# A change to a kernel

A Trainium2 kernel in raw Bass. Each change is traced through the code before it is run; then its result is given, and at the end why.

## The inputs

From the reference program:

~~~python
kernel_name = 'mk_adaln_d1_jaxref_r4_b06c38'
~~~

The reference program's inputs, by name, type and shape:

~~~text
L0_attn_x: float32 [1, 2048, 512]
L0_attn_w_qkv: float32 [512, 1536]
L0_attn_b_qkv: float32 [1536]
L0_attn_w_out: float32 [512, 512]
L0_attn_b_out: float32 [512]
L0_ffn_gate_up_packed: int32 [2816, 64]
L0_ffn_gate_up_scales: float16 [4, 2816]
L0_ffn_down_packed: int32 [512, 176]
L0_ffn_down_scales: float16 [11, 512]
L0_c: float32 [1, 512]
L0_wmod: float32 [512, 3072]
~~~

## The kernel

This version passes the check below. Parts that the changes do not touch are left out, as marked.

~~~python
from contextlib import ExitStack
import concourse.bass as bass
from concourse import mybir
P = 128
S, D, H = 2048, 512, 16
HD = D // H
KT = D // P
C = 512
TC = C // P
NC = S // C
ST = S // P
HG = P // HD
NG = H // HG
NI = 1408
IT = NI // P
GU = 2 * NI
WG = 16
NIB = 8
DN = IT * D // NG
PC = GU + DN
# ... lines 21 to 27 left out
F16, BF16, I32 = mybir.dt.float16, mybir.dt.bfloat16, mybir.dt.int32
# ... lines 29 to 31 left out
def phase_a(nc, io, keep):
    QK = 2 * KT
    QS = 4
    with ExitStack() as ctx:
        def sb(name, shape, dt=F32):
            return ctx.enter_context(nc.sbuf_tensor(name, shape, dt))
        def sem(name):
            return ctx.enter_context(nc.semaphore(name))
# ... lines 40 to 56 left out
        h_hi = sb("h_hi_a", [P, 2, KT, C], F32R)
        h_lo = sb("h_lo_a", [P, 2, KT, C], F32R)
# ... lines 59 to 102 left out
        def _(sp):
            for started in (*qk_out, *v_out):
                sp.sem_inc(started, 1)
            def load_x(i):
                sp.dma_start(xs[:, :, :], io["x"][bass.ds(i * C, C), :]
                             .rearrange("(t p) d -> p t d", p=P)).then_inc(x_loaded, 16)
            for t in range(TC):
                sp.dma_start(xs[:, t, :], io["x"][t * P:(t + 1) * P, :]).then_inc(x0_loaded[t], 16)
# ... lines 111 to 152 left out
        def _(act):
            act.sem_inc(qk_evac, 2)
            act.sem_inc(ht_done, 1)
            act.dma_start(c_row[:, :], io["c"].partition_broadcast(P)).then_inc(small_loaded, 16)
            act.dma_start(bias_qk[:, :], io["bias_qk"]).then_inc(small_loaded, 16)
            act.dma_start(bias_v[:, :], io["bias_v"].partition_broadcast(P)).then_inc(small_loaded, 16)
# ... lines 159 to 188 left out
            def chunk(i, more):
                for n in range(QK):
# ... lines 191 to 197 left out
                    nc.scalar.activation(qf[:, n % 2, :], qk_ps[n % 2][:, :], ACT.Identity,
                                         bias=bias_qk[:, n:n + 1],
                                         scale=HD ** -0.5 if n < KT else 1.0).then_inc(qk_evac, 1)
# ... lines 201 to 209 left out
        def _(dve):
            dve.sem_inc(v_evac, 2)
            dve.sem_inc(h_lo_done, 1)
            dve.sem_inc(qk_lo_done, 1)
            def statistics(i, t):
# ... lines 215 to 220 left out
                dve.sem_inc(stats_seen, 1)
                nc.vector.bn_aggr(mv[:, t, :], stats[:, t, :]).then_inc(mv_done, 1)
            def normalize(i):
                dve.wait_ge(sd_done, i + 1)
                nc.vector.reciprocal(rstd[:, 1, :], rstd[:, 0, :]).then_inc(rstd_done, 1)
                dve.wait_ge(rstd_done, i + 1)
                dve.wait_ge(tp_done, i * KT + 1)
                for t in range(TC):
                    nc.vector.tensor_scalar(xn[:, t, :], xs[:, t, :], mv[:, t, 0:1], rstd[:, 1, t:t + 1],
                                            ALU.subtract, ALU.mult).then_inc(xn_done, 1)
            def split_h(i, tiles=range(KT)):
# ... lines 232 to 234 left out
                for f in tiles:
                    dve.wait_ge(ht_done, i * KT + f + 2)
                    nc.vector.tensor_copy(h_hi[:, i % 2, f, :], ht[:, f, :]).then_inc(h_hi_done, 1)
# ... lines 238 to 245 left out
            def modulation(n):
                m = MOD_ORDER[n]
                dve.wait_ge(mod_loaded[n % 2], 16 * (n // 2) + 16)
                for f in range(KT):
# ... lines 250 to 252 left out
                    last = nc.vector.scalar_tensor_tensor(
                        out=mod_junk[:, :], in0=mod_w[:, n % 2, f, :], scalar=1.0, in1=c_row[:, :],
                        op0=ALU.mult, op1=ALU.mult, accum_out=mods[:, m, f:f + 1]).then_inc(clamp_step, 1)
# ... lines 256 to 273 left out
                else:
                    nc.vector.tensor_scalar(mods[:, m, :], mods[:, m, :], 1.0, None, ALU.mult).then_inc(mod_done, 1)
# ... lines 276 to 318 left out
        def _(pe):
            pe.sem_inc(tp_done, 1)
            pe.sem_inc(qk_ready, 1)
            pe.sem_inc(v_ready, 1)
# ... lines 323 to 330 left out
            def project(i, kind, n):
# ... lines 332 to 337 left out
                for f in range(KT):
                    if (kind, n) == UNITS[0]:
                        pe.wait_ge(h_lo_done, i * KT + f + 2)
                    if kind == "qk":
                        cols = slice(n * P, (n + 1) * P)
                        parts = [(w_hi[:, f, cols], h_hi[:, i % 2, f, :]), (w_lo[:, f, cols], h_hi[:, i % 2, f, :]),
                                 (w_hi[:, f, cols], h_lo[:, i % 2, f, :])]
                        out = qk_ps[n % 2]
                    else:
                        rows = slice(n * P, (n + 1) * P)
                        wv = slice(2 * D, 3 * D)
                        parts = [(h_hi[:, i % 2, f, rows], w_hi[:, f, wv]), (h_hi[:, i % 2, f, rows], w_lo[:, f, wv]),
# ... lines 350 to 364 left out
def attention_and_feed_forward(nc, io, keep):
    BR, XR, PR = 3, 3, 3
    STRIPS = [slice(n * HD, (n + 1) * HD) for n in range(P // HD)]
    ROWM = 3 * HD
    PIECES = 6
    PW = PC // PIECES
    DOWN_PIECES = DN // PW
    STEPS = [TC * (c + 1) for c in range(NC)]
    NSTEP = sum(STEPS)
    ROUND = [(g, c, k) for g in range(NG) for c in range(NC) for k in range(STEPS[c])]
    START = {(g, c): ROUND.index((g, c, 0)) for g in range(NG) for c in range(NC)}
    LAST = NG - 1
    def units(g, c):
        return [(g, c, t, j, b) for t in range(TC) for j in range(HG) for b in range(c + 1)]
    UNIT = [x for g in range(NG) for c in range(NC) for x in units(g, c)]
    AHEAD = 44
    PLAN = [[] for _ in ROUND]
    ROWS_AT = [[] for _ in ROUND]
    for g in range(NG):
        todo = [x for x in UNIT[AHEAD:] if x[0] == g]
        first, end = (0, START[0, 3] - 3) if g == 0 else (START[g - 1, 3] - 2, START[g, 3] - 2)
        for n, x in enumerate(todo):
            at = first + n * (end - first) // len(todo)
            PLAN[at].append(x)
            if x[2:] == (TC - 1, HG - 1, x[1]):
                ROWS_AT[at + 1].append(x[:2])
                assert at + 1 < START[x[:2]]
    ROW_ORDER = [(0, 0)] + [x for at in ROWS_AT for x in at]
    assert UNIT[len(units(0, 0)) - 1] == units(0, 0)[-1]
    PIECE_ORDER = [(2 * u + s, p) for u in range(NG // 2)
# ... lines 395 to 397 left out
    PIECES_AT = [[] for _ in ROUND]
    for n in range(NPIECE // 2):
        PIECES_AT[START[0, 3] + 5 * n if n < 8 else START[1, 3] + 4 * (n - 8)].append(n)
        PIECES_AT[START[2, 0] + 2 + 7 * n // 2].append(NPIECE // 2 + n)
    GATES_AT = START[1, 0]
    WO_AT = {START[LAST, 1] + 2 * k: k for k in range(KT)}
    BIAS_AT = START[LAST, 2] + 2
    SPLIT_AT = {START[LAST, 3] - 1: 0, START[LAST, 3]: 1}
    FRONT_AT = {START[LAST, 3] + 1 + 3 * t: t for t in range(TC)}
# ... lines 407 to 412 stand in the diff
        return (t + 1) * P if b == c else C
    LAG = 2
# ... lines 415 to 427 left out
    with ExitStack() as ctx:
        def sb(name, offset, shape, dt=F32):
            return nc.alloc_sbuf_tensor_at(name, shape, dt, offset=HOME + offset)
        def sem(name):
            return ctx.enter_context(nc.semaphore(name))
        q_st = [sb("q_st0", 0, [P, HG, S], F16), sb("q_st1", 69632, [P, HG, S], F16)]
        k_st = [sb("k_st0", 187008, [P, HG, S], F16), sb("k_st1", 86016, [P, HG, S], F16)]
        v_g = [sb("v_g0", 16384, [P, ST, P]), sb("v_g1", 102400, [P, ST, P])]
        w_gu_all = sb("w_gu", 24576, [P, KT * GU], F16)
        w_dn_all = sb("w_dn", 47104, [P, IT * D], F32R)
        prob = sb("prob", 110592, [P, PR, HG, C])
# ... lines 439 to 449 stand in the diff
        row_max = sb("row_max", 209792, [P, TC * HG])
        max16 = sb("max16", 209856, [P, TC * HG], F16)
        ones = sb("ones", 209888, [P, HD])
        shift = sb("shift", 210016, [P, 1], I32)
        full_scale = sb("full_scale", 210048, [P, 1], F16)
        sc16 = sb("sc16", 210080, [P, GU // P * KT], F16)
        sc = sb("sc", 210272, [P, GU // P * KT])
        eps = sb("eps_c", 210624, [P, 2])
        stats = sb("stats_c", 210656, [P, TC, 6])
        mv = sb("mv_c", 210752, [P, TC, 2])
# ... lines 460 to 465 stand in the diff
        xy = sb("xy", 16384, [P, KT, C])
# ... lines 467 to 474 stand in the diff
        h1 = sb("h1", 108544, [P, 2, C])
        h1_hi = sb("h1_hi", 112640, [P, HB, C], F32R)
# ... lines 477 to 482 left out
        def banks(*names):
            with ExitStack() as stack:
                return [stack.enter_context(nc.psum_tensor(name, [P, C], F32)) for name in names]
# ... lines 486 to 492 left out
        q_loaded = [sem(f"q_loaded{s}") for s in range(2)]
        k_loaded = [sem(f"k_loaded{s}") for s in range(2)]
        v_loaded = [sem(f"v_loaded{s}") for s in range(2)]
        packed_loaded = [sem(f"packed_loaded{n}") for n in range(2)]
        shift_loaded = sem("shift_loaded")
        wo_loaded = sem("wo_loaded")
        wo_split = sem("wo_split")
# ... lines 500 to 510 left out
        sc_ready = sem("sc_ready")
        rows_read = sem("rows_read")
        prob_ready = sem("prob_ready")
# ... lines 514 to 526 stand in the diff
        decoded = sem("decoded")
        scales_loaded = sem("scales_loaded")
        b_loaded = sem("b_loaded")
# ... lines 530 to 541 left out
        x1_done = sem("x1_done")
# ... lines 543 to 585 left out
        def _(sp):
            sp.dma_start(shift[:, :], io["shifts"]).then_inc(shift_loaded, 16)
            for cols, loaded in ((slice(0, C), first_loaded[0]), (slice(C, 2 * C), first_loaded[1]),
                                 (slice(2 * C, S), rest_loaded)):
                for stack, tile, parts in ((k_st[0], KT, (0, 1, 0)), (q_st[0], 0, (0, 0, 1))):
                    for n, part in enumerate(parts):
                        sp.dma_start(stack[n * HD:(n + 1) * HD, :, cols],
                                     io["qk_parts"][tile, part].rearrange("(j d) s -> d j s", j=HG)[:, :, cols])\
                          .then_inc(loaded, 16)
                if loaded is first_loaded[1]:
                    for s in range(2):
                        sp.dma_start(k_st[s][ROWM:ROWM + 1, :, :], io["minus_unit"]).then_inc(units_loaded, 16)
            sp.dma_start(v_g[0][:, :, :], io["v_rows"][:, 0:P].rearrange("(t p) d -> p t d", p=P))\
              .then_inc(v_loaded[0], 16)
            sp.dma_start(io["gate_row"].rearrange("g (f p) -> p g f", p=P), keep["gates"][:, :, :],
                         allow_slow_non_contiguous=True).then_inc(gates_sent, 16)
            sp.dma_start(gab[:, :], io["b_out"].partition_broadcast(P)).then_inc(b_loaded, 16)
            sp.dma_start(sc16[:, :], io["scales"]).then_inc(scales_loaded, 16)
# ... lines 604 to 627 stand in the diff
            def load_x(i):
                sp.dma_start(x1_rows(i, 0, TC), io["x"][bass.ds(i * C, C), :]
                             .rearrange("(t p) d -> p t d", p=P)).then_inc(x_loaded, 16)
            def tail(i, last=False):
                for t in range(TC):
# ... lines 633 to 636 left out
                    sp.dma_start(io["out"][bass.ds(i * C + t * P, P), :], ht[:, t, :]).then_inc(out_sent, 16)
            def chunk(i, first, last):
                if not last:
                    sp.wait_ge(tp_done, i * KT + KT)
                    sp.wait_ge(y_loaded, i * 16 + 16)
                    sp.sem_inc(xy_free, 1)
                    load_y(i + 1)
                if not first:
                    tail(i - 1)
                if not last:
                    sp.wait_ge(x_loaded, i * 16 + 16)
                    sp.sem_inc(x_free, 1)
                    load_x(i + 1)
# ... lines 650 to 658 stand in the diff
            with sp.Fori(1, NC - 1) as i:
                chunk(i, False, False)
            chunk(NC - 1, False, True)
            tail(NC - 1, True)
# ... lines 663 to 669 stand in the diff
            nc.gpsimd.memset(eps[:, 0:1], EPS).then_inc(consts_c, 1)
            nc.gpsimd.memset(eps[:, 1:2], RMS_EPS).then_inc(consts_c, 1)
            nc.gpsimd.memset(full_scale[:, :], 2.0 ** 14).then_inc(full_scale_set, 1)
            pool.wait_ge(full_scale_set, 1)
            def values(n):
                return code[:, n % 2, :].bitcast(F16).rearrange("p (w h) -> p w h", h=2)[:, :, 1]
            def down_count(n):
                return n // (2 * PIECES) * (2 * DOWN_PIECES) + n % (2 * PIECES)
            def unpack(n):
                g, p = PIECE_ORDER[n]
                pool.wait_ge(masked, n + 1)
                nc.gpsimd.tensor_tensor(w_gu_all[:, g * GU + p * PW:g * GU + (p + 1) * PW], values(n),
                                        full_scale[:, :].to_broadcast([P, PW]), ALU.mult).then_inc(decoded, 1)
            def unpack_down(n):
                g, p = PIECE_ORDER[n]
                at = g * DN + p * PW - GU
                d = down_count(n)
                pool.wait_ge(scale_loaded, 16 * d + 16)
                pool.wait_ge(masked, n + 1)
                nc.gpsimd.tensor_tensor(down_val[:, :], values(n), down_scale[:, :], ALU.mult).then_inc(decoded, 1)
                pool.wait_ge(decoded, n + 3)
                if d + 1 < NG * DOWN_PIECES:
                    load_scale(d + 1)
                high = w_dn_all[:, at:at + PW]
                nc.gpsimd.tensor_copy(high, down_val[:, :]).then_inc(down_hi_done, 1)
# ... lines 695 to 697 left out
                nc.gpsimd.tensor_tensor(down_lo[:, :], down_val[:, :], high.bitcast(F32),
                                        ALU.subtract).then_inc(down_lo_done, 1)
                pool.wait_ge(down_lo_done, d + 2)
                pool.dma_start(io["w_dn_lo"][:, at:at + PW], down_lo[:, :]).then_inc(down_out, 16)
            def load_scale(d):
# ... lines 703 to 716 stand in the diff
                    .then_inc(y_out, 16)
            def gate_out_weights(k):
                if k == 0:
                    pool.wait_ge(wo_loaded, 16)
                    pool.wait_ge(gates_loaded, 16)
                nc.gpsimd.tensor_tensor(wo_stage[:, k, :], wo_stage[:, k, :], gate_rows[:, 0, :], ALU.mult)\
                  .then_inc(wo_split, 1)
                pool.wait_ge(wo_split, 3 * k + 1)
                nc.gpsimd.tensor_copy(wo_hi[:, k, :], wo_stage[:, k, :]).then_inc(wo_split, 1)
                pool.wait_ge(wo_split, 3 * k + 2)
                nc.gpsimd.tensor_tensor(wo_lo[:, k, :], wo_stage[:, k, :], wo_hi[:, k, :].bitcast(F32),
                                        ALU.subtract).then_inc(wo_split, 1)
# ... lines 729 to 734 left out
            def hidden(i, o):
                pool.wait_ge(silu_done, i * IT + o + 1)
                pool.wait_ge(d_read, i * ND + DB + d_place(o, 1, KT - 1) + 1)
                nc.gpsimd.tensor_tensor(h1[:, o % 2, :], h1[:, o % 2, :], gu[:, o % 2, 1, :], ALU.mult)\
# ... lines 739 to 742 left out
                                        ALU.subtract).then_inc(h1_lo_done, 1)
            def finish(i, tiles=range(TC)):
# ... lines 745 to 750 stand in the diff
                        hidden(i, o - 1)
                        low(i, o - 1)
                    if not first and o == 3:
                        finish(i - 1)
# ... lines 755 to 767 stand in the diff
                        load_piece(n + 2)
                    if n % (2 * PIECES) < 2 * DOWN_PIECES:
# ... lines 770 to 776 left out
            pool.wait_ge(step_done, NG * NSTEP + NSTEP + PR)
            pool.wait_ge(down_out, 16 * NG * DOWN_PIECES)
            for (a, b), loaded in zip(LO_PARTS, lo_loaded):
                pool.dma_start(w_dn_lo[:, a:b, :], io["w_dn_lo"].rearrange("p (t o) -> p t o", t=IT)[:, a:b, :])\
                  .then_inc(loaded, 16)
# ... lines 782 to 787 left out
        def _(act):
            act.sem_inc(prob_ready, 1)
            act.sem_inc(y_copied, 1)
            act.sem_inc(sums_copied, 1)
            act.sem_inc(a_read, 1)
            entry = [0]
            def rows(g, c):
                act.wait_ge(sc_ready, entry[0] + 1)
                for j in range(HG):
                    nc.scalar.copy(q_st[g % 2][ROWM:ROWM + 1, j, c * C:(c + 1) * C],
                                   sc_ps[entry[0] % BR][j * HD:j * HD + 1, :]).then_inc(rows_read, 1)
                entry[0] += 1
            def exponentials(at, g, c, k):
                for j in range(HG):
                    act.wait_ge(sc_ready, entry[0] + 1)
                    if j == 0:
                        act.wait_ge(step_done, at + NSTEP + 1)
                    nc.scalar.activation(prob[:, at % PR, j, lo(c, k):C], sc_ps[entry[0] % BR][:, lo(c, k):C],
                                         ACT.Exp).then_inc(prob_ready, 1)
                    entry[0] += 1
# ... lines 808 to 816 stand in the diff
                nc.scalar.activation(rstd[:, 0, :], mv[:, :, 1], ACT.Sqrt, bias=eps[:, 0:1]).then_inc(sd_done, 1)
            def modulate(i, f):
# ... lines 819 to 855 left out
            def chunk(i, first, last):
                if not first:
# ... lines 858 to 860 left out
                for o in range(IT + 1):
# ... lines 862 to 873 left out
                    if (o, 1) in TAIL_AT and not first:
# ... lines 875 to 877 left out
                    if (o, 1) in TP_AT and not last:
                        if TP_AT[o, 1] == 0 and not first:
# ... lines 880 to 886 left out
            for at, (g, c, k) in enumerate(ROUND):
                exponentials(at, g, c, k)
                if k == 0 and at:
                    copy_out(*ROUND[at - 1][:2])
# ... lines 891 to 895 left out
            copy_out(LAST, NC - 1)
# ... lines 897 to 910 left out
                                     scale=DOWN_SCALE ** 2 / D).then_inc(rms_done, 1)
        @block.vector
# ... lines 913 to 920 stand in the diff
            dve.wait_ge(shift_loaded, 16)
# ... lines 922 to 933 stand in the diff
                for g, c, t, j, b in todo:
                    n = unit[0]
                    dve.wait_ge(mx_ready, n + 1)
                    nc.vector.reduce_max(max_part[:, t * HG + j, b:b + 1], mx_ps[n % XR][:, 0:bank_width(c, t, b)], X)\
                      .then_inc(mx_free, 1)
                    unit[0] += 1
                    if (t, j, b) == (TC - 1, HG - 1, c):
                        dve.wait_ge(mx_free, n + 1 + MX0 + XR)
                        nc.vector.reduce_max(row_max[:, :], max_part[:, :, 0:c + 1], X).then_inc(row_max_done, 1)
                        chunks[0] += 1
# ... lines 944 to 960 stand in the diff
                dve.wait_ge(scales_loaded, 16)
                nc.vector.tensor_tensor(gab[:, :], gab[:, :], gate_rows[:, 0, :], ALU.mult).then_inc(gab_done, 1)
                nc.vector.tensor_scalar(gate_rows[:, 1, :], gate_rows[:, 1, :], DOWN_SCALE, None, ALU.mult)\
                  .then_inc(gate_scaled, 1)
                nc.vector.tensor_copy(sc[:, :], sc16[:, :]).then_inc(scaled, 1)
            def split_y(i, t):
# ... lines 967 to 969 left out
                cols = slice(t * P, (t + 1) * P)
                nc.vector.tensor_copy(y_hi[:, t % 2, :, :], xy[:, :, cols]).then_inc(y_hi_done, 1)
                dve.wait_ge(y_hi_done, i * TC + t + 1)
                nc.vector.tensor_tensor(y_lo[:, t % 2, :, :], xy[:, :, cols], y_hi[:, t % 2, :, :].bitcast(F32),
                                        ALU.subtract).then_inc(y_lo_done, 1)
            def residual(i, t):
                dve.wait_ge(prod_ready, i * TC + t + 2)
                dve.wait_ge(bias_added, i * TC + t + 1)
                nc.vector.tensor_tensor(row_tile(i, t), row_tile(i, t), front_bank(i, t)[:, :], ALU.add)\
                  .then_inc(x1_done, 1)
            def statistics(i, t):
                dve.wait_ge(x1_done, i * TC + t + 2)
                dve.sem_inc(rows_seen, 1)
                nc.vector.bn_stats(stats[:, t, :], row_tile(i, t)).then_inc(stats_done, 1)
                dve.wait_ge(stats_done, i * TC + t + 1)
                dve.sem_inc(rows_seen, 1)
                nc.vector.bn_aggr(mv[:, t, :], stats[:, t, :]).then_inc(mv_done, 1)
            def normalize(i):
                dve.wait_ge(sd_done, i + 1)
                nc.vector.reciprocal(rstd[:, 1, :], rstd[:, 0, :]).then_inc(rstd_done, 1)
                dve.wait_ge(rstd_done, i + 1)
                dve.wait_ge(y_lo_done, i * TC + TC)
                for t in range(TC):
                    nc.vector.tensor_scalar(xy[:, t, :], row_tile(i, t), mv[:, t, 0:1], rstd[:, 1, t:t + 1],
                                            ALU.subtract, ALU.mult).then_inc(xn_done, 1)
            def split_h(i):
                for f in range(KT):
                    dve.wait_ge(ht_done, i * KT + f + 1)
                    nc.vector.tensor_copy(h_hi[:, f, :], ht[:, f, :]).then_inc(h_hi_done, 1)
                    dve.wait_ge(h_hi_done, i * KT + f + 1)
                    nc.vector.tensor_tensor(h_lo[:, f, :], ht[:, f, :], h_hi[:, f, :],
                                            ALU.subtract).then_inc(h_lo_done, 1)
            def add_group(i, o, s, k):
# ... lines 1003 to 1008 left out
                nc.vector.scalar_tensor_tensor(out=gu[:, o % 2, s, :], in0=d_ps[n % DB][:, :],
                                               scalar=sc_gu[:, s * IT + o, k:k + 1], in1=gu[:, o % 2, s, :],
                                               op0=ALU.mult, op1=ALU.add).then_inc(d_read, 1)
# ... lines 1012 to 1015 left out
            def tail_norm(i, tiles):
                if 0 in tiles:
                    dve.wait_ge(rms_done, i + 1)
                    nc.vector.reciprocal(rms[:, 1, :], rms[:, 0, :]).then_inc(rms_inv, 1)
                    dve.wait_ge(rms_inv, i + 1)
                for t in tiles:
                    nc.vector.scalar_tensor_tensor(out=ht[:, t, :], in0=ht[:, t, :], scalar=rms[:, 1, t:t + 1],
                                                   in1=gate_rows[:, 1, :], op0=ALU.mult, op1=ALU.mult)\
                      .then_inc(normed, 1)
            def hidden_last(i, o):
                dve.wait_ge(silu_done, i * IT + o + 1)
                dve.wait_ge(d_read, i * ND + DB + d_place(o, 1, KT - 1) + 1)
                nc.vector.tensor_tensor(h1[:, o % 2, :], h1[:, o % 2, :], gu[:, o % 2, 1, :], ALU.mult)\
# ... lines 1029 to 1032 left out
            def rows_last(i):
                dve.wait_ge(out_sent, i * (16 * TC))
                for t in range(TC):
                    dve.wait_ge(rms_done, i + t + 1)
                    nc.vector.reciprocal(rms[:, 1, t:t + 1], rms[:, 0, t:t + 1]).then_inc(rms_inv, 1)
                    dve.wait_ge(rms_inv, i + t + 1)
                    nc.vector.scalar_tensor_tensor(out=ht[:, t, :], in0=acc_ps[t][:, :], scalar=rms[:, 1, t:t + 1],
                                                   in1=gate_rows[:, 1, :], op0=ALU.mult, op1=ALU.mult)\
# ... lines 1041 to 1044 left out
            def chunk(i, first, last):
                if not first:
                    acc_out(i - 1)
                for o in range(IT):
                    for k in range(1, KT):
                        for s in range(2):
                            add_group(i, o, s, k)
                        if not first and (o, k) == (3, 1):
                            tail_norm(i - 1, (2, 3))
                        if not last:
                            place = o * (KT - 1) + k - 1
                            for (tile, slot), t in PROD_AT.items():
# ... lines 1057 to 1061 left out
                                if after == 2 and t + 2 < TC:
                                    split_y(i + 1, t + 2)
                            if o == 3 and k < KT - 1:
# ... lines 1065 to 1072 stand in the diff
                    split_h(i + 1)
            maxima(UNIT[:AHEAD])
            for at in range(len(ROUND)):
# ... lines 1076 to 1079 left out
                    split_y(0, SPLIT_AT[at])
                for part in range(KT):
# ... lines 1082 to 1089 stand in the diff
                    t = FRONT_AT[at]
                    if t + 2 < TC:
# ... lines 1092 to 1104 left out
        def _(pe):
            pe.sem_inc(step_done, NSTEP + PR)
            pe.sem_inc(prod_ready, 1)
            unit, exps, copies = [0], [0], [0]
            readers = []
            def unit_scores(x):
# ... lines 1111 to 1116 left out
                for m, strip in enumerate(STRIPS):
                    last = nc.tensor.matmul(mx_ps[bank][strip, 0:w], q_st[s][0:ROWM, j, q0 + m * HD:q0 + (m + 1) * HD],
                                            k_st[s][0:ROWM, j, b * C:b * C + w], start=True, stop=(b < c),
                                            tile_position=(0, m * HD))
                if b == c:
                    for m, strip in enumerate(STRIPS):
                        last = nc.tensor.matmul(mx_ps[bank][strip, w - P:w], keep["identb"][:, strip],
                                                keep["mask_qk"][:, :], start=False, stop=True, tile_position=(0, m * HD))
# ... lines 1125 to 1129 left out
            def maxima(todo):
                for x in todo:
# ... lines 1132 to 1134 left out
                    if g and x[1:] == (0, 0, 0, 0):
                        pe.wait_ge(q_loaded[g % 2], 48 * ((g - 1) // 2 + 1))
                        pe.wait_ge(k_loaded[g % 2], 48 * ((g - 1) // 2 + 1))
# ... lines 1138 to 1150 left out
            def scores(g, c, k, heads):
                a, s = lo(c, k), g % 2
                for j in heads:
                    bank = sc_ps[len(readers) % BR]
                    wait_free()
                    if k == 0 and j == 0:
                        pe.wait_ge(rows_read, HG * (ROW_ORDER.index((g, c)) + 1))
# ... lines 1158 to 1170 left out
            def values_product(at):
                g, c, k = ROUND[at]
                a = lo(c, k)
                pe.wait_ge(prob_ready, HG * at + HG + 1)
                if k == c == 0:
                    pe.wait_ge(v_loaded[g % 2], g // 2 * 16 + 16)
                if k == 0:
                    pe.wait_ge(y_copied, g * NC + c + 1)
# ... lines 1179 to 1182 left out
            def sums(at):
                g, c, k = ROUND[at]
                a = lo(c, k)
                if k == 0:
                    pe.wait_ge(sums_copied, g * NC + c + 1)
# ... lines 1188 to 1191 left out
                last.then_inc(step_done, 1)
            def out_product(i, t):
                if isinstance(i, int) and i == 0:
                    if t == 0:
                        pe.wait_ge(wo_split, 3 * KT)
                        pe.wait_ge(mx_free, MX0 + XR + len(UNIT))
                    elif t == TC - 1:
                        pe.wait_ge(x1_done, 2)
                elif t:
                    pe.wait_ge(x1_done, i * TC + t + 1)
# ... lines 1202 to 1207 left out
            def transposes(i, f):
                if f == 0:
                    pe.wait_ge(x1_done, i * TC + TC + 1)
# ... lines 1211 to 1216 left out
            def group_sum(i, o, s, k):
                cols = slice((s * IT + o) * P, (s * IT + o + 1) * P)
                if o == s == 0:
                    pe.wait_ge(h_lo_done, i * KT + k + 1)
                if k:
                    n = d_place(o, s, k)
                    if isinstance(i, int) and i == 0 and n == 0:
                        pe.wait_ge(y_copied, NG * NC + 1)
                        pe.wait_ge(sums_copied, NG * NC + 1)
# ... lines 1226 to 1233 left out
            def down(i, t, r, first):
# ... lines 1235 to 1241 left out
                for (a, _), loaded in zip(LO_PARTS, lo_loaded):
                    if (t, r) == (a, 0) and first:
                        pe.wait_ge(loaded, 16)
# ... lines 1245 to 1275 left out
            for at, (g, c, k) in enumerate(ROUND):
# ... lines 1277 to 1292 left out
            values_product(len(ROUND) - 1)
            sums(len(ROUND) - 1)
# ... lines 1295 to 1297 left out
            pe.wait_ge(down_hi_done, NG * DOWN_PIECES)
# ... lines 1299 to 1302 left out
def adaln_layer(nc, io):
    with ExitStack() as ctx:
        def sb(name, shape, dt=F32):
            return ctx.enter_context(nc.sbuf_tensor(name, shape, dt))
        keep = {
            "ident": sb("ident", [P, P]), "ident16": sb("ident16", [P, P], F16), "identb": sb("identb", [P, P], BF16),
            "mask_qk": sb("mask_qk", [P, P], BF16), "mask_kq": sb("mask_kq", [P, P], BF16),
            "gates": sb("gates", [P, 2, KT]), "ffn_mod": sb("ffn_mod", [P, 2, KT]),
# ... lines 1311 to 1317 stand in the diff
def kernel(L0_attn_x, L0_attn_w_qkv, L0_attn_b_qkv, L0_attn_w_out, L0_attn_b_out, L0_ffn_gate_up_packed,
           L0_ffn_gate_up_scales, L0_ffn_down_packed, L0_ffn_down_scales, L0_c, L0_wmod):
# ... lines 1320 to 1326 left out
    a = {k: np.asarray(v) for k, v in locals().items() if k.startswith("L0_")}
    gu = a["L0_ffn_gate_up_packed"][gu_order].T.reshape(KT, WG, GU)
    dn = a["L0_ffn_down_packed"][fo].T.reshape(IT, WG, D).transpose(1, 0, 2).reshape(WG, NG, DN).transpose(1, 0, 2)
    gus = a["L0_ffn_gate_up_scales"][:, gu_order].reshape(KT, GU // P, P).transpose(2, 1, 0).reshape(P, -1)
    arrays = {
# ... lines 1332 to 1337 left out
        "w_out": a["L0_attn_w_out"][:, fo].reshape(KT, P, D),
        "b_out": a["L0_attn_b_out"][fo],
        "minus_unit": np.full((1, HG, S), -M_UNIT, np.float16),
        "packed": np.tile(np.concatenate([gu, dn], axis=2), (1, NIB, 1)),
# ... lines 1342 to 1345 left out
    arrays = {k: np.ascontiguousarray(v) for k, v in arrays.items()}
    nc = bacc.Bacc("TRN2", target_bir_lowering=False, num_devices=1)
    io = {k: nc.dram_tensor(f"in_{k}", v.shape, mybir.dt.from_np(v.dtype), kind="ExternalInput").ap()
          for k, v in arrays.items()}
    io["out"] = nc.dram_tensor("out_0", (S, D), F32, kind="ExternalOutput").ap()
    adaln_layer(nc, io)
    r = run_bass_kernel_spmd(nc, [{f"in_{k}": v for k, v in arrays.items()}], core_ids=[0])
# ... lines 1353 to 1355 left out
~~~

## The check

Each version is built for the chip and then run in the instruction-level simulator with its race detector on. The run must end, and the outputs must be finite and agree with the reference within bounds. A version can fail by a data race, a semaphore race, a deadlock, NaN or inf, wrong values, a read of memory that it has not written, or a refusal by the build. The simulator fills memory that was never written with NaN and refuses most reads of bytes that still belong to an earlier tile.

## Change 1, to the kernel above

~~~diff
--- before.py
+++ after.py
@@ -407,6 +407,8 @@
     MX0 = 1000
     PACE = 2
     DELAY = 2
+    COPIED = 0
+    FOLD, TURN, SPREAD, SCALE, SEND = (COPIED + n for n in (1, 4, 3, 6, 7))
     def lo(c, k):
         return max(0, k - TC * c) * P
     def bank_width(c, t, b):
@@ -439,11 +441,11 @@
         y = sb("y", 159744, [P, 2, C])
         sums_sb = sb("sums_sb", 163840, [P, C])
         packed = sb("packed", 165888, [P, 2, PW], I32)
-        bits = sb("bits", 171520, [P, PW], I32)
-        code = sb("code", 174336, [P, 2, PW], I32)
-        down_val = sb("down_val", 179968, [P, PW])
-        down_scale = sb("down_scale", 182784, [P, PW], F16)
-        down_lo = sb("down_lo", 184192, [P, PW], F32R)
+        code = sb("code", 171520, [P, 2, PW], I32)
+        down_val = sb("down_val", 177152, [P, PW])
+        down_scale = sb("down_scale", 179968, [P, PW], F16)
+        down_lo = sb("down_lo", 181376, [P, PW], F32R)
+        recip = sb("recip", 184192, [P, C])
         gate_rows = sb("gate_rows", 203392, [P, 2, D])
         gab = sb("gab", 207488, [P, D])
         max_part = sb("max_part", 209536, [P, TC * HG, NC])
@@ -460,6 +462,7 @@
         rstd = sb("rstd_c", 210784, [P, 2, TC])
         sq = sb("sq", 210816, [P, TC])
         rms = sb("rms", 210848, [P, 2, TC])
+        folded = sb("folded", -64, [P, C // HD])
         wo_hi = sb("wo_hi", 0, [P, KT, D], F32R)
         wo_lo = sb("wo_lo", 8192, [P, KT, D], F32R)
         wo_stage = sb("wo_stage", 16384, [P, KT, D])
@@ -467,8 +470,8 @@
         x1 = sb("x1", 187008, [P, 2 * TC, D])
         y_hi = sb("y_hi", 165888, [P, 2, KT, P], F32R)
         y_lo = sb("y_lo", 169984, [P, 2, KT, P], F32R)
-        h_hi = sb("h_hi_c", 174336, [P, KT, C], F16)
-        h_lo = sb("h_lo_c", 178432, [P, KT, C], F16)
+        h_hi = sb("h_hi_c", 174080, [P, KT, C], F16)
+        h_lo = sb("h_lo_c", 178176, [P, KT, C], F16)
         w_dn_lo = sb("w_dn_lo_sb", 69632, [P, IT, D], F32R)
         ht = sb("ht_c", 92160, [P, KT, C])
         gu = sb("gu", 100352, [P, 2, 2, C])
@@ -514,13 +517,16 @@
         step_done = sem("step_done")
         y_copied = sem("y_copied")
         sums_copied = sem("sums_copied")
+        sums_out = sem("sums_out")
+        folded_loaded = sem("folded_loaded")
         recip_done = sem("recip_done")
+        recip_out = sem("recip_out")
+        recip_loaded = sem("recip_loaded")
         gates_sent = sem("gates_sent")
         gates_loaded = sem("gates_loaded")
         gate_scaled = sem("gate_scaled")
         y_done = sem("y_done")
         y_out = sem("y_out")
-        y_free = sem("y_free")
         shifted = sem("shifted")
         masked = sem("masked")
         full_scale_set = sem("full_scale_set")
@@ -604,24 +610,42 @@
             sp.wait_ge(gates_sent, 16)
             sp.dma_start(gate_rows[:, :, :].rearrange("p g d -> p (g d)"),
                          io["gate_row"].rearrange("g d -> (g d)").partition_broadcast(P)).then_inc(gates_loaded, 16)
-            def load(g):
+            def load(g, n):
                 s = g % 2
-                progress = max(0, g - 1) * NSTEP + NSTEP + PR
-                for n, part in enumerate((0, 1, 0)):
-                    sp.wait_ge(step_done, progress + 2 * PACE * n)
-                    sp.dma_start(k_st[s][n * HD:(n + 1) * HD, :, :],
-                                 io["qk_parts"][g + KT, part].rearrange("(j d) s -> d j s", j=HG))\
-                      .then_inc(k_loaded[s], 16)
-                    part = (0, 0, 1)[n]
-                    sp.wait_ge(step_done, progress + 2 * PACE * n + PACE)
-                    sp.dma_start(q_st[s][n * HD:(n + 1) * HD, :, :],
-                                 io["qk_parts"][g, part].rearrange("(j d) s -> d j s", j=HG))\
-                      .then_inc(q_loaded[s], 16)
-                sp.wait_ge(step_done, progress + 6 * PACE)
-                sp.dma_start(v_g[s][:, :, :], io["v_rows"][:, g * P:(g + 1) * P].rearrange("(t p) d -> p t d", p=P))\
-                  .then_inc(v_loaded[s], 16)
-            for g in range(1, NG):
-                load(g)
+                sp.wait_ge(step_done, max(0, g - 1) * NSTEP + PACE * n + NSTEP + PR)
+                if n == 6:
+                    sp.dma_start(v_g[s][:, :, :], io["v_rows"][:, g * P:(g + 1) * P].rearrange("(t p) d -> p t d", p=P))\
+                      .then_inc(v_loaded[s], 16)
+                else:
+                    stack, tile, parts, loaded = ((k_st, g + KT, (0, 1, 0), k_loaded),
+                                                  (q_st, g, (0, 0, 1), q_loaded))[n % 2]
+                    sp.dma_start(stack[s][n // 2 * HD:(n // 2 + 1) * HD, :, :],
+                                 io["qk_parts"][tile, parts[n // 2]].rearrange("(j d) s -> d j s", j=HG))\
+                      .then_inc(loaded[s], 16)
+            def fold(n):
+                sp.wait_ge(sums_copied, n + 2)
+                sp.dma_start(io["sums_row"][:, :], sums_sb[:, :]).then_inc(sums_out, 16)
+                sp.wait_ge(sums_out, 16 * n + 16)
+                for j in range(HG):
+                    sp.dma_start(folded[j * HD:(j + 1) * HD, :],
+                                 io["sums_row"][j * HD, :].rearrange("(i e) -> i e", i=HD)).then_inc(folded_loaded, 16)
+            def spread(n):
+                sp.wait_ge(recip_done, n + 1)
+                sp.dma_start(io["recip_row"].rearrange("j (i e) -> (j i) e", i=HD), folded[:, :]).then_inc(recip_out, 16)
+                sp.wait_ge(recip_out, 16 * n + 16)
+                sp.wait_ge(y_done, n + 1)
+                for j in range(HG):
+                    sp.dma_start(recip[j * HD:(j + 1) * HD, :], io["recip_row"][j, :].partition_broadcast(HD))\
+                      .then_inc(recip_loaded, 16)
+            for at in range(START[LAST, 1] - 1):
+                for g in range(1, NG):
+                    if (at - max(0, g - 1) * NSTEP) in range(0, 7 * PACE, PACE):
+                        load(g, (at - max(0, g - 1) * NSTEP) // PACE)
+                for (g, c), start in START.items():
+                    if at == start + STEPS[c] + FOLD:
+                        fold(g * NC + c)
+                    if at == start + STEPS[c] + SPREAD:
+                        spread(g * NC + c)
             def load_y(i):
                 sp.dma_start(xy[:, :, :], io["y_cols"][:, bass.ds(i * C, C)]
                              .rearrange("(f p) s -> p f s", p=P)).then_inc(y_loaded, 16)
@@ -650,9 +674,14 @@
             sp.wait_ge(step_done, LAST * NSTEP + NSTEP + PR)
             sp.dma_start(wo_stage[:, :, :], io["w_out"].rearrange("k p d -> p k d")).then_inc(wo_loaded, 16)
             load_x(0)
+            fold(LAST * NC)
+            spread(LAST * NC)
             sp.wait_ge(wo_split, 3 * KT)
             sp.wait_ge(y_out, 16 * (LAST * NC + 1))
             load_y(0)
+            for c in range(1, NC):
+                fold(LAST * NC + c)
+                spread(LAST * NC + c)
             sp.wait_ge(y_out, 16 * (LAST * NC + 2))
             chunk(0, True, False)
             sp.wait_ge(y_out, 16 * NG * NC)
@@ -663,7 +692,6 @@
             sp.wait_ge(out_sent, 16 * NC * TC)
         @block.gpsimd
         def _(pool):
-            pool.sem_inc(y_free, 2)
             for started in (h1_done, h1_lo_done):
                 pool.sem_inc(started, 1)
             pool.sem_inc(down_lo_done, 1)
@@ -703,14 +731,12 @@
                 pool.dma_start(down_scale[:, :], io["down_scales"][d * PW:(d + 1) * PW].partition_broadcast(P))\
                     .then_inc(scale_loaded, 16)
             def load_piece(n):
-                pool.wait_ge(shifted, n + 1)
+                if n >= 2:
+                    pool.wait_ge(masked, n - 1)
                 g, p = PIECE_ORDER[n]
                 pool.dma_start(packed[:, n % 2, :], io["packed"][g, :, p * PW:(p + 1) * PW])\
                     .then_inc(packed_loaded[n % 2], 16)
             def send(n):
-                if n:
-                    pool.wait_ge(y_out, 16 * n)
-                    pool.sem_inc(y_free, 1)
                 pool.wait_ge(y_done, n + 2)
                 g, c = divmod(n, NC)
                 pool.dma_start(io["y_cols"][g * P:(g + 1) * P, c * C:(c + 1) * C], y[:, c % 2, :])\
@@ -745,6 +771,7 @@
                 for t in tiles:
                     pool.wait_ge(normed, i * TC + t + 1)
                     nc.gpsimd.tensor_tensor(ht[:, t, :], ht[:, t, :], row_tile(i, t), ALU.add).then_inc(out_ready, 1)
+            OVER = [n for n in range(NG * NC - NC, NG * NC) if START[LAST, n % NC] + STEPS[n % NC] + SEND >= len(ROUND)]
             def chunk(i, first, last):
                 for o in range(IT + 1):
                     if o >= 1 and not (last and o == IT):
@@ -755,13 +782,14 @@
                     if not last and o == 4:
                         add_bias(i + 1)
                     if first and o == 6:
-                        send(NG * NC - 1)
+                        for n in OVER:
+                            send(n)
             load_scale(0)
             load_piece(0)
             load_piece(1)
             for at in range(len(ROUND)):
                 for (g, c), start in START.items():
-                    if at == start + STEPS[c] + DELAY - 1:
+                    if at == start + STEPS[c] + SEND:
                         send(g * NC + c)
                 for n in PIECES_AT[at]:
                     if n + 2 < NPIECE:
@@ -808,9 +836,11 @@
             def copy_out(g, c):
                 n = g * NC + c
                 act.wait_ge(step_done, START[g, c] + STEPS[c] + NSTEP + PR)
-                act.wait_ge(y_free, n + 1)
+                if n >= 2:
+                    act.wait_ge(y_out, 16 * (n - 1))
                 nc.scalar.copy(y[:, c % 2, :], y_ps[:, :]).then_inc(y_copied, 1)
-                act.wait_ge(y_done, n + 1)
+                if n:
+                    act.wait_ge(sums_out, 16 * n)
                 nc.scalar.copy(sums_sb[:, :], sum_ps[:, :]).then_inc(sums_copied, 1)
             def deviation(i):
                 act.wait_ge(mv_done, i * TC + TC)
@@ -913,8 +943,7 @@
         def _(dve):
             nc.vector.memset(ones[:, :], 1.0).then_inc(consts, 1)
             dve.sem_inc(mx_free, MX0 + XR)
-            dve.sem_inc(shifted, 2)
-            for started in (y_done, recip_done, x1_done):
+            for started in (y_done, x1_done):
                 dve.sem_inc(started, 1)
             dve.sem_inc(decoded, 2)
             dve.sem_inc(d_read, DB)
@@ -922,12 +951,12 @@
             def decode(n, half):
                 if half == 0:
                     dve.wait_ge(packed_loaded[n % 2], 16 * (n // 2) + 16)
-                    nc.vector.tensor_scalar(bits[:, :], packed[:, n % 2, :], shift[:, :], 3,
+                    nc.vector.tensor_scalar(packed[:, n % 2, :], packed[:, n % 2, :], shift[:, :], 3,
                                             ALU.logical_shift_left, ALU.arith_shift_right).then_inc(shifted, 1)
                 else:
-                    dve.wait_ge(shifted, n + 3)
+                    dve.wait_ge(shifted, n + 1)
                     dve.wait_ge(decoded, n + 1)
-                    nc.vector.tensor_scalar(code[:, n % 2, :], bits[:, :], 0x8E000000 - 2 ** 32, None,
+                    nc.vector.tensor_scalar(code[:, n % 2, :], packed[:, n % 2, :], 0x8E000000 - 2 ** 32, None,
                                             ALU.bitwise_and).then_inc(masked, 1)
             unit, chunks = [0], [0]
             def maxima(todo):
@@ -944,17 +973,13 @@
                         dve.wait_ge(row_max_done, chunks[0])
                         nc.vector.tensor_scalar(max16[:, :], row_max[:, :], 1.0 / M_UNIT, None, ALU.mult)\
                           .then_inc(max16_done, 1)
-            def normalize_heads(g, c, quarter):
-                n = g * NC + c
-                if quarter == 0:
-                    dve.wait_ge(sums_copied, n + 2)
-                cols = slice(quarter * P, (quarter + 1) * P)
-                nc.vector.reciprocal(sums_sb[:, cols], sums_sb[:, cols]).then_inc(recip_done, 1)
-                if quarter == KT - 1:
-                    dve.wait_ge(recip_done, KT * n + KT + 1)
-                    dve.wait_ge(y_copied, n + 2)
-                    nc.vector.tensor_tensor(y[:, c % 2, :], y[:, c % 2, :], sums_sb[:, :], ALU.mult)\
-                      .then_inc(y_done, 1)
+            def invert_sums(n):
+                dve.wait_ge(folded_loaded, 16 * HG * (n + 1))
+                nc.vector.reciprocal(folded[:, :], folded[:, :]).then_inc(recip_done, 1)
+            def scale_heads(n):
+                dve.wait_ge(recip_loaded, 16 * HG * (n + 1))
+                dve.wait_ge(y_copied, n + 2)
+                nc.vector.tensor_tensor(y[:, n % NC % 2, :], y[:, n % NC % 2, :], recip[:, :], ALU.mult).then_inc(y_done, 1)
             def gates():
                 dve.wait_ge(gates_loaded, 16)
                 dve.wait_ge(b_loaded, 16)
@@ -1065,8 +1090,10 @@
                                 split_y(i + 1, k - 1)
                     if not first and o == 2:
                         tail_norm(i - 1, (0, 1))
-                    if first and 1 <= o <= KT:
-                        normalize_heads(LAST, NC - 1, o - 1)
+                    if first and o == 2:
+                        invert_sums(NG * NC - 1)
+                    if first and o == 4:
+                        scale_heads(NG * NC - 1)
                     if not last and o == NORM_AT:
                         normalize(i + 1)
                 if not last:
@@ -1082,8 +1109,10 @@
                     a, b = len(todo) * part // KT, len(todo) * (part + 1) // KT
                     maxima(todo[a:b])
                     for (g, c), start in START.items():
-                        if at == start + STEPS[c] + DELAY - 1:
-                            normalize_heads(g, c, part)
+                        if at == start + STEPS[c] + TURN and part == 0:
+                            invert_sums(g * NC + c)
+                        if at == start + STEPS[c] + SCALE and part == 0:
+                            scale_heads(g * NC + c)
                     for n in PIECES_AT[at] if part % 2 == 0 else []:
                         decode(n, part // 2)
                 if at in FRONT_AT:
@@ -1311,7 +1340,8 @@
         }
         io["w_dn_lo"] = nc.dram_tensor("w_dn_lo", [P, IT * D], F32R, kind="Internal").ap()
         for name, shape, dt in (("qk_parts", [2 * KT, 2, P, S], F16), ("v_rows", [S, D], F32), ("y_cols", [D, S], F32),
-                                ("gate_row", [2, D], F32)):
+                                ("gate_row", [2, D], F32),
+                                ("sums_row", [P, C], F32), ("recip_row", [HG, C], F32)):
             io[name] = nc.dram_tensor(name, shape, dt, kind="Internal").ap()
         phase_a(nc, io, keep)
         attention_and_feed_forward(nc, io, keep)
~~~

### Trace

1. Hunks in order.
 - Constants: FOLD=1, TURN=4, SPREAD=3, SCALE=6, SEND=7, each counted in rounds after a chunk ends.
 - Layout: `bits` goes. `code`, `down_val`, `down_scale` and `down_lo` move down, `recip` is new at 184192, `folded` at -64, and `h_hi`/`h_lo` move down by 256.
 - Semaphores: `sums_out`, `folded_loaded`, `recip_out` and `recip_loaded` come; `y_free` goes.
 - SP: `load(g, n)` is split, `fold` and `spread` are added, driven by a loop over `at`, plus calls for the last group.
 - Pool: the `load_piece` wait changes, `send` loses its `y_free` part, `OVER` is added, and sends move to SEND.
 - ACT: `copy_out` waits on `y_out` and `sums_out`.
 - DVE: starting increments go, decoding is in place on `packed`, `invert_sums` and `scale_heads` replace `normalize_heads`.
 - DRAM: `sums_row` [128, 512] and `recip_row` [4, 512].

2. Numbers. HD = 512/16 = 32, HG = 4, NG = 4, NC = 4, TC = 4. STEPS = [4, 8, 12, 16], NSTEP = 40, and ROUND has 160 entries. START[g, c] = 40g + {0, 4, 12, 24}. The chunk ends are 4, 12, 24, 40, 44, 52, 64, 80, 84, 92, 104, 120, 124, 132, 144, 160 for n = 0 to 15.

3. Layout. PW = 4224/6 = 704. `packed` ends at 165888+5632 = 171520, `code` at 177152, `down_val` at 179968, `down_scale` at 181376, `down_lo` at 184192, `recip` at 186240, below `x1` at 187008. `y_lo` ends at 174080 where `h_hi` begins, and `h_lo` ends at 182272, below `recip`. `folded` is 16 fp32, 64 bytes, just under HOME. The definition of HOME is left out, so whether those bytes are free is not decided here.

4. Does the fold carry the right data? `sums_row[j * HD, :]` viewed as 32 rows of 16 lands on partitions j*32 to j*32+31. `spread` writes (j i) e back, so `recip_row[j]` holds 512 values in order, and each is broadcast over 32 partitions. The values fit the former full-width reciprocal. The partition dimension is dim 0 of every SBUF pattern, as the Trainium skill's SBUF page demands.

5. In-place decoding. `load_piece(2)` waits `masked` >= 1, meaning piece 0 has been read by its mask. Piece n uses slot n%2, so its shift and mask precede the refill. The mask waits `shifted` >= n+1, which without the removed starting 2 is exactly its own shift. The `code` slot waits `decoded` >= n+1 with 2 given at the start, so piece n-2 has been unpacked. This closes.

6. Slots of `y`. `copy_out(n)` waits `y_out` >= 16(n-1), so sends 0 to n-2 have landed; slot c%2 alternates across groups since NC is even. For n=5 the copy comes near round 52 and send(3) at 47, so there is no cycle. `send(n)` waits `y_done` >= n+2 with 1 given at the start, which is n+1 scalings. `OVER`: n=14 gives 144+7 = 151 < 160, n=15 gives 167, so only 15 is sent late, in the first feed-forward chunk. Good.

7. `sums_sb`. `copy_out(n)` waits `sums_out` >= 16n, and `fold(n)` waits `sums_copied` >= n+2 with 1 at the start. One DMA at a time increments `sums_out`, since SP waits 16n+16 before going on. The full 16 is needed for landing, and that is what is awaited.

8. Early trips of the SP loop. n=0: fold at 5, spread at 7; DVE inverts at 8 and scales at 10. Spread stops SP until DVE reaches round 8, but DVE at 8 needs no load SP has yet to issue: group 1 loads sit at rounds 0 to 12 and its maxima begin at START[0, 3]-2 = 22. Middle trip: n=3 has fold 41, spread 43; n=4 has fold 45, spread 47. `spread(4)` waits `y_done` >= 5, met by scale 3 at round 46. No cycle there.

9. Last trips of the SP loop. `for at in range(START[LAST, 1] - 1)` is range(124 - 1), so `at` runs 0 to 122. Which calls of group 2's last chunk, n=11, fall inside? START[2, 3] + STEPS[3] = 104+16 = 120. FOLD puts fold(11) at 121, inside. SPREAD puts spread(11) at 120+3 = 123, outside. n=10: end 104, spread 107, inside.

10. Is spread(11) called elsewhere? After the loop the explicit calls are `fold(LAST * NC)`, `spread(LAST * NC)`, which is n=12, then `LAST * NC + c` for c = 1 to 3, which is 13 to 15. The SP stretches around the loop and these calls stand in the diff or the kernel; the four lines left out there lie inside `tail`. So n=11 gets a fold and no spread.

11. Consequence on DVE. At round 120+4 = 124 `invert_sums(11)` waits `folded_loaded` >= 64*12 = 768, supplied by folds 0 to 11, and passes. At round 126 `scale_heads(11)` waits `recip_loaded` >= 16*4*12 = 768. Spreads 0 to 10 give 11*64 = 704. Only SP can add more.

12. Consequence on SP. The next spread is spread(12), whose first line waits `recip_done` >= 13. The starting increment of `recip_done` is removed, so 13 needs inversions 0 to 12. `invert_sums(12)` is at DVE round 124+4 = 128, behind the stuck `scale_heads(11)` at 126. SP waits for DVE and DVE for SP. Even had that wait passed, `recip_out` would reach 12*16 = 192 against the awaited 208.

13. Could a race be met earlier from the same hole? fold(12) overwrites `folded` with no wait on `recip_done` >= 12. It needs `sums_copied` >= 14, hence PE finishing round 123. PE's maxima in rounds near 124 need `mx_free` from DVE three banks behind (group 3 has 160 units over rounds 102 to 141, four a round), so DVE is close to or past round 124. The exact place of `sums` relative to maxima in PE's loop is left out. A lack of order is possible here, whereas the missing increments are certain.

14. Weighing. A certain circular wait exists near rounds 126 to 128: DVE on `recip_loaded` 768 with 704 available, SP on `recip_done` 13 with 12 available. The possible lack of order on `folded` around fold(12) ranks below it, and HOME stays unseen. The forecast is that the kernel hangs before the last group finishes.

Verdict before the run: it deadlocks (chance of passing: 3 in 100).

### Result

The version failed with a semaphore race.

~~~text
SemaphoreRace: Activation (I-2923) waits for semaphore $182 y_out >= 16, which can be met by Pool (I-2102) (incremented it to 16) and also by Pool (I-2104) (incremented it to 32): on hardware the wait may pass after either.
~~~

## Trying a fix

Activation's wait for `y_out` >= 16 is in `copy_out(2)`: `16 * (n - 1)` with n = 2. It must count `send(0)`, which brings `y_out` to 16. `send(1)` brings it to 32, and the change deleted `pool.wait_ge(y_out, 16 * n)` from `send`. `send(1)` now waits only for `y_done` >= 3, so its increment is ordered after neither Activation's wait nor the completion of `send(0)`. A repair can order successive sends. Restoring that one line in `send` does so for every wait on `y_out`, SP's included; `y_free` stays gone. Steps 9 to 12 found a separate fault that this message does not name: `spread(11)` falls at 123, outside `range(124 - 1)`. The loop's bound is mended too.

~~~diff
--- before.py
+++ after.py
@@ -638,5 +638,5 @@
                     sp.dma_start(recip[j * HD:(j + 1) * HD, :], io["recip_row"][j, :].partition_broadcast(HD))\
                       .then_inc(recip_loaded, 16)
-            for at in range(START[LAST, 1] - 1):
+            for at in range(START[LAST, 1]):
                 for g in range(1, NG):
                     if (at - max(0, g - 1) * NSTEP) in range(0, 7 * PACE, PACE):
@@ -738,4 +738,6 @@
                     .then_inc(packed_loaded[n % 2], 16)
             def send(n):
+                if n:
+                    pool.wait_ge(y_out, 16 * n)
                 pool.wait_ge(y_done, n + 2)
                 g, c = divmod(n, NC)
~~~

Each send follows the landing of the one before, so a later `y_out` increment is ordered after those counted. With 123 inside the loop, `spread(11)` brings `recip_loaded` to 768 and precedes `fold(12)`, which also protects `folded`. Nothing it awaits needs a later SP command. Risks remain in the layout: `folded` lies under an unseen HOME, `y_lo` now overlaps `code`, and `h_lo` overlaps `down_lo`, whose last DMA read may lack an order. They look smaller than the cured faults. Chance of passing: 75 in 100.

The patched version passed the check.

The run confirms that the patched version passes the check; it was not run on a chip. The `send` hunk cures the fault by restoring an order that the old kernel had. It gives up having two sends in flight, one per slot of `y`, and holds Pool until the previous one has landed. No run tested the loop bound alone, and the overlaps named in the forecast raised no error. The DVE and PE loops are partly left out, so the forecast's claim that `spread(11)` awaits nothing that needs a later SP command rests on the run as well as on the printed lines.

## Why change 1 failed

The deciding rule is from the Trainium skill's DMA page. A DMA's semaphore is raised by up to 16 engines that finish independently, so two DMAs in flight on one semaphore can fill each other's count. Before the change, Pool's wait between sends kept only one in flight.

By that page a chip may be harmed: `copy_out(2)` may overwrite slot 0 of `y` while send(0) still reads it.

The trace in hindsight. Step 6 went wrong: "`copy_out(n)` waits `y_out` >= 16(n-1), so sends 0 to n-2 have landed". It took a total as proof of which DMAs had landed. Step 1 had listed the removal only as the `y_free` part of `send`, and so passed over the wait on `y_out` in it. Step 7 asked exactly this of `sums_out` and found one DMA at a time, but step 6 did not ask it of `y_out`. The deleted `pool.wait_ge(y_out, 16 * n)` in `send` would have shown it, with send(0) at round 11, send(1) at 19 and `copy_out(2)` at 24.

Steps 9 to 12 hold by recount. The hang they describe was never run by itself, since the race is met first near round 24. In the patched version spread(11) comes at 123. Its place before fold(12) also orders `folded`, the doubt of step 13. Step 14 ranked the late hang first because step 6 had closed the earlier fault.

To carry over. When a change removes a wait that serialised DMAs incrementing one semaphore, look at every remaining wait on it for a DMA that the wait does not count. Such a DMA is safe if its increment is ordered after the wait, or after the increments that the wait counts. If it is ordered after neither, the cumulative count no longer shows that the earlier DMA has landed.
